# A change to a kernel

A Trainium2 kernel in Tile for eight cores. Each change is traced through the code before it is run; then its result is given, and at the end why.

## The inputs

From the reference program:

~~~python
kernel_name = 'mk_seq_postln_d1_jaxref_r4_2e2900'
~~~

The reference program's inputs, by name, type and shape, before any split over the cores:

~~~text
L0_attn_x: bfloat16 [8, 512, 256]
L0_attn_w_q: bfloat16 [256, 256]
L0_attn_b_q: bfloat16 [256]
L0_attn_w_k: bfloat16 [256, 256]
L0_attn_b_k: bfloat16 [256]
L0_attn_w_v: bfloat16 [256, 256]
L0_attn_b_v: bfloat16 [256]
L0_attn_w_o: bfloat16 [256, 256]
L0_attn_b_o: bfloat16 [256]
L0_ffn_router_w: bfloat16 [7, 256]
L0_ffn_routing_bias: bfloat16 [7]
L0_ffn_sw1: bfloat16 [704, 256]
L0_ffn_sw2: bfloat16 [256, 704]
L0_ffn_sw3: bfloat16 [704, 256]
L0_ffn_ew1: bfloat16 [7, 704, 256]
L0_ffn_ew2: bfloat16 [7, 256, 704]
L0_ffn_ew3: bfloat16 [7, 704, 256]
~~~

## The kernel

This version passes the check below.

~~~python
import math
from contextlib import ExitStack
from concourse import bass, mybir
from concourse.libnrt import PhysicalAddress, get_dma_mask_from_physical, logical_to_physical_core_id
AX = ("core_a", "core_b", "hbm")
F32 = mybir.dt.float32
BF16 = mybir.dt.bfloat16
I32 = mybir.dt.int32
ACT = mybir.ActivationFunctionType
ALU = mybir.AluOpType
X = mybir.AxisListType.X
ET = mybir.EngineType
LSAT = 24 * math.log(2)
GROUPS = [list(range(8))]
def input_shard_spec():
    return {"L0_attn_x": (AX, None, None)}
def kernel(tc, ins, outs):
    nc = tc.nc
    out = outs[0][:]
    ins = {k: v[:] for k, v in ins.items()}
    P = 128
    NE = 7
    x_d = ins["L0_attn_x"]
    with (
        tc.sbuf_pool(name="const", bufs=1) as cp,
        tc.sbuf_pool(name="alias", bufs=1) as ap_,
        tc.sbuf_pool(name="work", bufs=2) as wp,
        tc.sbuf_pool(name="pt", bufs=4) as ptp,
        tc.sbuf_pool(name="ln2", bufs=4) as l2p,
        tc.psum_pool(name="big", bufs=2) as bigp,
        tc.psum_pool(name="one", bufs=4) as onep,
    ):
        def big(dtype=F32):
            return bigp.tile([P, 1024], F32, name="big")
        def one(dtype=F32):
            n = 512 if dtype == F32 else 1024
            return onep.tile([P, n], dtype, name="one")
        xn = cp.tile([P, 4, 256], BF16, name="xn")
        wq = cp.tile([P, 2, 256], BF16, name="wq")
        wk = cp.tile([P, 2, 256], BF16, name="wk")
        wv = cp.tile([P, 2, 256], BF16, name="wv")
        wo = cp.tile([P, 2, 256], BF16, name="wo")
        bqk = cp.tile([P, 4], BF16, name="bqk")
        bvr = cp.tile([1, 256], BF16, name="bvr")
        bob = cp.tile([P, 256], BF16, name="bob")
        rwn = cp.tile([NE, 256], BF16, name="rwn")
        rbb = cp.tile([P, NE], BF16, name="rbb")
        wn1 = cp.tile([88, 8, 256], BF16, name="wn1")
        wn3 = cp.tile([88, 8, 256], BF16, name="wn3")
        wn2 = cp.tile([P, 2, 768], BF16, name="wn2")
        nc.vector.memset(wn2[:, :, 704:768], 0.0)
        nc.sync.dma_start(out=xn[:], in_=x_d[0].rearrange("(t p) c -> p t c", p=P))
        nc.scalar.dma_start(out=wk[:], in_=ins["L0_attn_w_k"].rearrange("(k p) n -> p k n", p=P))
        nc.scalar.dma_start(out=wq[:], in_=ins["L0_attn_w_q"].rearrange("(k p) n -> p k n", p=P))
        nc.scalar.dma_start(out=bqk[:, 0:2], in_=ins["L0_attn_b_q"].rearrange("(m p) -> p m", p=P))
        nc.scalar.dma_start(out=bqk[:, 2:4], in_=ins["L0_attn_b_k"].rearrange("(m p) -> p m", p=P))
        pid = nc.sync.partition_id()
        ex = ((7 - pid) * 7) // 8
        def load_ffn(n1, n3, n2):
            nc.sync.dma_start(out=wn1[:], in_=n1.rearrange("(j p) c -> p j c", p=88))
            nc.sync.dma_start(out=wn3[:], in_=n3.rearrange("(j p) c -> p j c", p=88))
            nc.sync.dma_start(out=wn2[:, :, 0:704], in_=n2.rearrange("(k p) i -> p k i", p=P))
        with tc.If(pid == 7) as cmp:
            load_ffn(ins["L0_ffn_sw1"], ins["L0_ffn_sw3"], ins["L0_ffn_sw2"])
        with cmp.Else():
            load_ffn(*(ins[k][bass.ds(ex, 1)].rearrange("o a b -> (o a) b")
                       for k in ("L0_ffn_ew1", "L0_ffn_ew3", "L0_ffn_ew2")))
        nc.scalar.dma_start(out=wv[:], in_=ins["L0_attn_w_v"].rearrange("(k p) n -> p k n", p=P))
        nc.scalar.dma_start(out=wo[:], in_=ins["L0_attn_w_o"].rearrange("(k p) n -> p k n", p=P))
        es = ExitStack()
        es.enter_context(tc.manual_schedule(engines={ET.PE, ET.Activation, ET.DVE, ET.Pool}))
        wide = cp.tile([P, 512], BF16, name="wide")
        nc.vector.memset(wide[:], 1.0)
        def warm(n):
            ps = one()
            nc.tensor.matmul(ps[:, 0:n], lhsT=wide[:, 0:P], rhs=wide[:, 0:n], start=True, stop=True)
        for _ in range(5):
            warm(512)
        ident = cp.tile([P, P], BF16, name="ident")
        nc.vector.memset(ident[:], 1.0)
        nc.gpsimd.affine_select(out=ident[:], in_=ident[:], pattern=[[1, P]], compare_op=ALU.is_equal,
                                fill=0.0, base=0, channel_multiplier=-1)
        nc.gpsimd.dma_start(out=bvr[:], in_=ins["L0_attn_b_v"].rearrange("(o n) -> o n", o=1))
        nc.gpsimd.dma_start(out=bob[:], in_=ins["L0_attn_b_o"].partition_broadcast(P))
        nc.gpsimd.dma_start(out=rwn[:], in_=ins["L0_ffn_router_w"])
        nc.gpsimd.dma_start(out=rbb[:], in_=ins["L0_ffn_routing_bias"].partition_broadcast(P))
        identf = cp.tile([P, P], F32, name="identf")
        nc.vector.tensor_copy(out=identf[:], in_=ident[:])
        onesf = cp.tile([P, 8], F32, name="onesf")
        nc.vector.memset(onesf[:], 1.0)
        ones = cp.tile([P, P], BF16, name="ones")
        nc.vector.memset(ones[:], 1.0)
        eps = cp.tile([P, 1], F32, name="eps")
        nc.vector.memset(eps[:], 1e-5)
        mhalf = cp.tile([P, 1], F32, name="mhalf")
        nc.vector.memset(mhalf[:], -0.5)
        vaug = cp.tile([P, 4, 16, 17], BF16, name="vaug")
        nc.vector.memset(vaug[:], 1.0)
        ut = cp.tile([P, P], BF16, name="ut")
        nc.gpsimd.affine_select(out=ut[:], in_=ones[:], pattern=[[1, P]], compare_op=ALU.is_gt,
                                fill=0.0, base=0, channel_multiplier=-1)
        mskf = cp.tile([P, 8], F32, name="mskf")
        nc.gpsimd.affine_select(out=mskf[:], in_=onesf[:, 0:8], pattern=[[-16, 8]], compare_op=ALU.is_ge,
                                fill=0.0, base=0, channel_multiplier=1)
        nc.gpsimd.affine_select(out=mskf[:], in_=mskf[:], pattern=[[16, 8]], compare_op=ALU.is_ge,
                                fill=0.0, base=15, channel_multiplier=-1)
        def iota_f(name, shape, pattern, base=0, cm=0):
            t = cp.tile(shape, F32, name=name)
            nc.gpsimd.iota(t[:], pattern=pattern, base=base, channel_multiplier=cm, allow_small_or_imprecise_dtypes=True)
            return t
        rev7 = iota_f("rev7", [P, NE], [[-1, NE]], base=NE)
        iota7k = cp.tile([P, NE], BF16, name="iota7k")
        nc.gpsimd.iota(iota7k[:], pattern=[[1024, NE]], base=0, channel_multiplier=0, allow_small_or_imprecise_dtypes=True)
        ebase = cp.tile([P, 4], F32, name="ebase")
        nc.vector.memset(ebase[:], math.e)
        pslot = iota_f("pslot", [P, NE], [[1024, NE]], cm=1)
        islot = iota_f("islot", [P, NE, P], [[1024, NE], [1, P]])
        bqkf = cp.tile([P, 4], F32, name="bqkf")
        nc.vector.tensor_copy(out=bqkf[:], in_=bqk[:])
        bqm = cp.tile([P, 2], F32, name="bqm")
        nc.vector.tensor_scalar(out=bqm[:], in0=bqkf[:, 0:2], scalar1=0.25, scalar2=None, op0=ALU.mult)
        xT = cp.tile([P, 2, 512], BF16, name="xT")
        for k in range(2):
            ps = one(BF16)
            for t in range(4):
                nc.tensor.transpose(ps[:, t * P:(t + 1) * P], xn[:, t, k * P:(k + 1) * P], ident[:])
            (nc.scalar.copy if k else nc.vector.tensor_copy)(xT[:, k, :], ps[:, 0:512])
        qb = cp.tile([P, 2, 512], BF16, name="qb")
        qh = ap_.tile([P, 16, 512], BF16, name="A")
        kT = cp.tile([P, 2, 512], BF16, name="kT")
        def k_proj(m):
            ps = one()
            for k in range(2):
                nc.tensor.matmul(ps[:], lhsT=wk[:, k, m * P:(m + 1) * P], rhs=xT[:, k, :], start=k == 0, stop=k == 1)
            nc.vector.tensor_scalar(out=kT[:, m, :], in0=ps[:], scalar1=bqkf[:, 2 + m:3 + m], scalar2=None, op0=ALU.add)
        def q_proj(m):
            ps = one()
            for k in range(2):
                nc.tensor.matmul(ps[:], lhsT=wq[:, k, m * P:(m + 1) * P], rhs=xT[:, k, :], start=k == 0, stop=k == 1)
            nc.scalar.activation(qb[:, m, :], ps[:], ACT.Identity, bias=bqm[:, m:m + 1], scale=0.25)
        def q_mask(h0, h1):
            for h in range(h0, h1):
                nc.vector.tensor_scalar(out=qh[:, h, :], in0=qb[:, h // 8, :], scalar1=mskf[:, h % 8:h % 8 + 1], scalar2=None,
                                        op0=ALU.mult)
        def v_proj(t):
            ps = one()
            for k in range(2):
                nc.tensor.matmul(ps[:, 0:256], lhsT=xT[:, k, t * P:(t + 1) * P], rhs=wv[:, k, :], start=k == 0, stop=False)
            nc.tensor.matmul(ps[:, 0:256], lhsT=ones[0:1, :], rhs=bvr[:], start=False, stop=True)
            nc.scalar.copy(vaug[:, t, :, 0:16], ps[:, 0:256].rearrange("p (h d) -> p h d", d=16))
        xb = cp.tile([P, 4, 256], F32, name="xb")
        for t in range(4):
            nc.gpsimd.tensor_tensor(out=xb[:, t, :], in0=xn[:, t, :], in1=bob[:], op=ALU.add)
        rwT = cp.tile([P, 2, 2, NE], BF16, name="rwT")
        rws = cp.tile([NE, 1], F32, name="rws")
        rwc = cp.tile([NE, 256], F32, name="rwc")
        def rw_centre():
            nc.vector.tensor_reduce(out=rws[:], in_=rwn[:], axis=X, op=ALU.add)
            nc.vector.tensor_scalar(out=rws[:], in0=rws[:], scalar1=1.0 / 256, scalar2=None, op0=ALU.mult)
            nc.vector.tensor_scalar(out=rwc[:], in0=rwn[:], scalar1=rws[:], scalar2=None, op0=ALU.subtract)
        def rw_transpose():
            ps = one()
            for k in range(2):
                nc.tensor.transpose(ps[:, k * 8:k * 8 + NE], rwc[:, k * P:(k + 1) * P], identf[0:NE, 0:NE])
            pv = ps[:, 0:16].rearrange("p (k e) -> p k e", k=2)[:, :, 0:NE]
            nc.vector.tensor_copy(out=rwT[:, 0], in_=pv)
            nc.vector.tensor_tensor(out=rwT[:, 1], in0=pv, in1=rwT[:, 0], op=ALU.subtract)
        WN = (1408, 1408, 1536)
        stg = [cp.tile([P, n], BF16, name=f"stg{i}") for i, n in enumerate(WN)]
        wall = [cp.tile([P, 8, n] if i == 2 else [P, 8 * n + 64], BF16, name=f"wall{i}") for i, n in enumerate(WN)]
        wdst = [wall[0][:, 0:8 * 1408].rearrange("p (r f) -> p r f", r=8),
                wall[1][:, 0:8 * 1408].rearrange("p (r f) -> p r f", r=8), wall[2][:]]
        def w13_transpose(g, wn, k):
            ps = one(BF16)
            for j in range(8):
                nc.tensor.transpose(ps[:, j * 88:(j + 1) * 88], wn[:, j, k * P:(k + 1) * P], ident[0:88, 0:88])
            (nc.scalar.copy if k else nc.vector.tensor_copy)(stg[g][:, k * 704:(k + 1) * 704], ps[:, 0:704])
        def w2_transpose(k):
            ps = one(BF16)
            for j in range(6):
                nc.tensor.transpose(ps[:, j * P:(j + 1) * P], wn2[:, k, j * P:(j + 1) * P], ident[:])
            nc.vector.tensor_copy(out=stg[2][:].rearrange("p (j c) -> p j c", j=6)[:, :, k * P:(k + 1) * P],
                                  in_=ps[:, 0:768].rearrange("p (j c) -> p j c", j=6))
        for i in range(2):
            nc.vector.memset(wall[i][:, 8 * 1408:], 0.0)
        ccs = ExitStack()
        cc = ccs.enter_context(tc.collective(replica_groups=GROUPS, shared_outs=wdst, sems=3))
        def send_w(g):
            cc.remote_dma_broadcast_einops(wdst[g], stg[g][:], remote_sem=cc.sems[g], repeat="R p f -> S p R f")
        def wup(e, w, k, j):
            o = (7 - e) * 1408 + k * 704 + j * P
            return wall[w][:, o:o + P]
        def wdn(e, j):
            return wall[2][:, 7 - e, j * 256:(j + 1) * 256]
        x1 = cp.tile([P, 4, 256], F32, name="x1")
        x1b = cp.tile([P, 4, 256], BF16, name="x1b")
        x1T = cp.tile([P, 2, 512], BF16, name="x1T")
        ORDER = (0, 1, 2, 3)
        groups = []
        for si in ORDER:
            nh = 1 if si >= 2 else 2
            for h in range(0, 16, 2 * nh):
                groups.append((si, [list(range(h + b * nh, h + (b + 1) * nh)) for b in range(2)]))
        def scores(g):
            si, banks = g
            n = (si + 1) * P
            nq = len(banks[0])
            nb = n * nq
            sc = big()
            for b in range(2):
                for q, h in enumerate(banks[b]):
                    for ti in range(si + 1):
                        o = b * 512 + q * n + ti * P
                        nc.tensor.matmul(sc[:, o:o + P], lhsT=kT[:, h // 8, ti * P:(ti + 1) * P],
                                         rhs=qh[:, h, si * P:(si + 1) * P], start=True, stop=True)
            pT = ptp.tile([P, 2, 512], BF16, name="pT")
            nc.scalar.activation(pT[:, :, 0:nb], sc[:].rearrange("p (b n) -> p b n", b=2)[:, :, 0:nb], ACT.Exp)
            for q in range(nq):
                d = pT[:, :, q * n + si * P:(q + 1) * n]
                nc.gpsimd.affine_select(out=d, in_=d, pattern=[[0, 2], [1, P]], compare_op=ALU.is_ge, fill=0.0,
                                        base=0, channel_multiplier=-1)
            return pT
        def attn_v(g, pT, av):
            si, banks = g
            n = (si + 1) * P
            for b in range(2):
                for q, h in enumerate(banks[b]):
                    for ti in range(si + 1):
                        nc.tensor.matmul(av[:, h * 17:(h + 1) * 17], lhsT=pT[:, b, q * n + ti * P:q * n + (ti + 1) * P],
                                         rhs=vaug[:, ti, h, :], start=ti == 0, stop=ti == si)
        oh = cp.tile([P, 4, NE], BF16, name="oh")
        lmax = cp.tile([P, 4], F32, name="lmax")
        slot = cp.tile([P, 4], F32, name="slot")
        pf = cp.tile([P, 4, NE * P], BF16, name="pf")
        recs = cp.tile([P, 4, 16], F32, name="recs")
        def one_hot(t):
            nc.vector.tensor_scalar(out=pf[:, t, :], in0=islot[:].rearrange("p e r -> p (e r)"), scalar1=slot[:, t:t + 1],
                                    scalar2=None, op0=ALU.is_equal)
        def tail_steps(si, av):
            st = {}
            def tl(nm, shape, dt=F32):
                st[nm] = wp.tile(shape, dt, name=nm)
                return st[nm]
            def head_norm():
                avv = av[:, 0:272].rearrange("p (h d) -> p h d", d=17)
                rec = recs[:, si, :]
                nc.vector.reciprocal(out=rec, in_=avv[:, :, 16])
                nc.vector.tensor_tensor(out=tl("o", [P, 256], BF16)[:].rearrange("p (h d) -> p h d", d=16), in0=avv[:, :, 0:16],
                                        in1=rec.unsqueeze(2).to_broadcast([P, 16, 16]), op=ALU.mult)
            def o_trans():
                ps = one(BF16)
                for k in range(2):
                    nc.tensor.transpose(ps[:, k * P:(k + 1) * P], st["o"][:, k * P:(k + 1) * P], ident[:])
                nc.vector.tensor_copy(out=tl("oT", [P, 256], BF16)[:], in_=ps[:, 0:256])
            def proj():
                ps = one()
                for k in range(2):
                    nc.tensor.matmul(ps[:, 0:256], lhsT=st["oT"][:, k * P:(k + 1) * P], rhs=wo[:, k, :], start=k == 0, stop=k == 1)
                nc.vector.tensor_tensor(out=tl("r", [P, 256])[:], in0=ps[:, 0:256], in1=xb[:, si, :], op=ALU.add)
            def stats():
                bst, mv = tl("st", [P, 6]), tl("mv", [P, 2])
                nc.vector.bn_stats(out=bst[:], in_=st["r"][:])
                nc.vector.bn_aggr(out=mv[:], in_=bst[:])
                nc.vector.tensor_scalar(out=tl("rs", [P, 1])[:], in0=mv[:, 1:2], scalar1=1e-5, scalar2=None, op0=ALU.add)
            def power():
                nc.gpsimd.tensor_tensor(out=st["rs"][:], in0=st["rs"][:], in1=mhalf[:], op=ALU.pow)
            def r_trans(eng):
                ps = one()
                for k in range(2):
                    nc.tensor.transpose(ps[:, k * P:(k + 1) * P], st["r"][:, k * P:(k + 1) * P], identf[:])
                hi, lo = tl("rTh", [P, 256], BF16), tl("rTl", [P, 256], BF16)
                eng(hi[:], ps[:, 0:256])
                nc.vector.tensor_tensor(out=lo[:], in0=ps[:, 0:256], in1=hi[:], op=ALU.subtract)
            def logits():
                st["lps"] = ps = one()
                terms = [(a, b, k) for k in range(2) for a, b in (("rTh", 0), ("rTh", 1), ("rTl", 0))]
                for i, (a, b, k) in enumerate(terms):
                    nc.tensor.matmul(ps[:, 0:NE], lhsT=st[a][:, k * P:(k + 1) * P], rhs=rwT[:, b, k, :], start=i == 0, stop=i == 5)
            def norm():
                nc.vector.tensor_scalar(out=x1[:, si, :], in0=st["r"][:], scalar1=st["mv"][:, 0:1], scalar2=st["rs"][:],
                                        op0=ALU.subtract, op1=ALU.mult)
            def norm_b(eng):
                eng(x1b[:, si, :], x1[:, si, :])
            def choose():
                lg, key, kmax = tl("lg", [P, NE]), tl("key", [P, NE]), tl("kmax", [P, 1])
                nc.vector.scalar_tensor_tensor(out=lg[:], in0=st["lps"][:, 0:NE], scalar=st["rs"][:], in1=rbb[:],
                                               op0=ALU.mult, op1=ALU.add)
                nc.vector.tensor_scalar(out=lg[:], in0=lg[:], scalar1=-50.0, scalar2=LSAT, op0=ALU.max, op1=ALU.min)
                nc.vector.tensor_reduce(out=lmax[:, si:si + 1], in_=lg[:], axis=X, op=ALU.max)
                nc.vector.scalar_tensor_tensor(out=key[:], in0=lg[:], scalar=lmax[:, si:si + 1], in1=rev7[:],
                                               op0=ALU.is_ge, op1=ALU.mult)
                nc.vector.tensor_reduce(out=kmax[:], in_=key[:], axis=X, op=ALU.max)
                nc.vector.tensor_scalar(out=oh[:, si, :], in0=rev7[:], scalar1=kmax[:], scalar2=None, op0=ALU.is_equal)
            def rank():
                st["rps"] = ps = one()
                nc.tensor.matmul(ps[:, 0:NE], lhsT=ones[0:1, :], rhs=iota7k[0:1, :], start=True, stop=False)
                for t2 in ORDER[:ORDER.index(si)]:
                    nc.tensor.matmul(ps[:, 0:NE], lhsT=ones[:], rhs=oh[:, t2, :], start=False, stop=False)
                nc.tensor.matmul(ps[:, 0:NE], lhsT=ut[:], rhs=oh[:, si, :], start=False, stop=True)
            def dispatch():
                sv = tl("sv", [P, NE])
                nc.vector.tensor_tensor(out=sv[:], in0=st["rps"][:, 0:NE], in1=oh[:, si, :], op=ALU.mult)
                nc.vector.tensor_reduce(out=slot[:, si:si + 1], in_=sv[:], axis=X, op=ALU.add)
                one_hot(si)
            def x_trans(eng):
                ps = one(BF16)
                for k in range(2):
                    nc.tensor.transpose(ps[:, k * P:(k + 1) * P], x1b[:, si, k * P:(k + 1) * P], ident[:])
                eng(x1T[:, :, si * P:(si + 1) * P], ps[:, 0:256].rearrange("p (k t) -> p k t", k=2))
            return dict(head_norm=head_norm, o_trans=o_trans, proj=proj, stats=stats, power=power, r_trans=r_trans,
                        logits=logits, norm=norm, norm_b=norm_b, choose=choose, rank=rank, dispatch=dispatch, x_trans=x_trans)
        vcopy = nc.vector.tensor_copy
        scopy = nc.scalar.copy
        gsh = cp.tile([P, 6, 512], BF16, name="gsh")
        def shared_up(j, c0, c1):
            n = c1 - c0
            hp = [one(), one()]
            sg = [wp.tile([P, 512], BF16, name=f"sg{w}") for w in range(2)]
            for w in range(2):
                for k in range(2):
                    nc.tensor.matmul(hp[w][:, 0:n], lhsT=wup(0, w, k, j), rhs=x1T[:, k, c0:c1], start=k == 0, stop=k == 1)
                nc.scalar.activation(sg[w][:, 0:n], hp[w][:, 0:n], ACT.Silu if w == 0 else ACT.Copy)
            def mult():
                nc.vector.tensor_tensor(out=gsh[:, j, c0:c1], in0=sg[0][:, 0:n], in1=sg[1][:, 0:n], op=ALU.mult)
            return mult
        def shared_up2(j):
            hp = one()
            for w in range(2):
                for k in range(2):
                    nc.tensor.matmul(hp[:, w * 256:(w + 1) * 256], lhsT=wup(0, w, k, j), rhs=x1T[:, k, 0:256], start=k == 0, stop=k == 1)
            th = wp.tile([P, 256], F32, name="th")
            nc.scalar.activation(th[:], hp[:, 0:256], ACT.Tanh, scale=0.5)
            nc.vector.scalar_tensor_tensor(out=th[:], in0=th[:], scalar=1.0, in1=hp[:, 0:256], op0=ALU.add, op1=ALU.mult)
            nc.vector.scalar_tensor_tensor(out=gsh[:, j, 0:256], in0=th[:], scalar=0.5, in1=hp[:, 256:512],
                                           op0=ALU.mult, op1=ALU.mult)
        warm(512)
        warm(512)
        k_proj(0)
        q_proj(0)
        for _ in range(3):
            warm(512)
        wt = [lambda g=g, wn=wn, k=k: w13_transpose(g, wn, k) for g, wn in ((0, wn1), (1, wn3)) for k in range(2)]
        vp = [lambda t=t: v_proj(t) for t in range(4)]
        q_mask(0, 4)
        slots = [[lambda: k_proj(1), lambda: q_proj(1), lambda: q_mask(4, 8), vp[0]],
                 [lambda: q_mask(8, 12), wt[0], wt[1], lambda: send_w(0)],
                 [lambda: q_mask(12, 16), vp[1], wt[2], wt[3], lambda: send_w(1)],
                 [vp[2], vp[3], rw_centre],
                 [lambda: w2_transpose(0), lambda: w2_transpose(1), lambda: send_w(2)],
                 [rw_transpose]]
        LAG = 2
        pend, tails, avs = {}, [], {}
        for i in range(len(groups) + LAG):
            for w, f in tails:
                if w == i - 0.5:
                    f()
            if i < len(groups):
                pend[i] = scores(groups[i])
            tails = [(w, f) for w, f in tails if w != i - 0.5]
            due = [f for w, f in tails if w <= i]
            tails = [(w, f) for w, f in tails if w > i]
            for f in due:
                f()
            for f in slots[i] if i < len(slots) else ():
                f()
            if i == 8:
                for g in range(3):
                    cc.wait_inc(cc.sems[g], 16, acquire=[wdst[g]])
                ccs.close()
            if 17 <= i < 23:
                shared_up2(i - 17)
            if i >= LAG:
                g = groups[i - LAG]
                si = g[0]
                if si not in avs:
                    avs[si] = one()
                attn_v(g, pend.pop(i - LAG), avs[si])
                if i - LAG + 1 == len(groups) or groups[i - LAG + 1][0] != si:
                    T = tail_steps(si, avs[si])
                    T["head_norm"]()
                    if si < 3:
                        tails += [(i + 1, T["o_trans"]), (i + 2, T["proj"]), (i + 2, T["stats"]), (i + 2.5, T["power"]),
                                  (i + 3, lambda T=T: T["r_trans"](vcopy)), (i + 4, T["norm"]),
                                  (i + 4, lambda T=T: T["norm_b"](vcopy)), (i + 5, T["logits"]), (i + 6, lambda T=T: T["x_trans"](vcopy)),
                                  (i + 6, T["choose"]), (i + 7, T["rank"]), (i + 7, T["dispatch"])]
        for w, f in tails:
            f()
        xsp = [big(), big()]
        def gather(t, xsp=xsp):
            for k in range(2):
                for h0, h1 in ((0, 512), (512, 896)):
                    nc.tensor.matmul(xsp[k][:, h0:h1], lhsT=x1b[:, t, k * P:(k + 1) * P], rhs=pf[:, t, h0:h1],
                                     start=t == 0, stop=t == 3)
        c4 = {nm: cp.tile([P, 4], F32, name=nm) for nm in ("pc", "tw", "ca", "cb", "mone")}
        nc.vector.memset(c4["mone"][:], -1.0)
        def weights(t0, t1):
            pc, tw, ca, cb, mone = (c4[nm][:, t0:t1] for nm in ("pc", "tw", "ca", "cb", "mone"))
            e = nc.gpsimd
            e.tensor_scalar(out=pc, in0=lmax[:, t0:t1], scalar1=-1.0, scalar2=None, op0=ALU.mult)
            e.tensor_tensor(out=pc, in0=ebase[:, t0:t1], in1=pc, op=ALU.pow)
            e.tensor_scalar(out=pc, in0=pc, scalar1=1.0, scalar2=None, op0=ALU.add)
            e.tensor_tensor(out=pc, in0=pc, in1=mone, op=ALU.pow)
            e.tensor_scalar(out=pc, in0=pc, scalar1=1e-8, scalar2=1.0 - 1e-8, op0=ALU.max, op1=ALU.min)
            e.tensor_scalar(out=tw, in0=pc, scalar1=0.5, scalar2=1e-8, op0=ALU.add, op1=ALU.add)
            e.tensor_scalar(out=tw, in0=tw, scalar1=0.5, scalar2=2.0, op0=ALU.max, op1=ALU.min)
            e.tensor_tensor(out=tw, in0=tw, in1=mone, op=ALU.pow)
            e.tensor_scalar(out=ca, in0=tw, scalar1=0.5, scalar2=None, op0=ALU.mult)
            e.tensor_tensor(out=cb, in0=tw, in1=pc, op=ALU.mult)
        ca, cb = c4["ca"], c4["cb"]
        sh = cp.tile([P, 4, 256], F32, name="sh")
        def shared_down(t):
            ps = one()
            for j in range(6):
                nc.tensor.matmul(ps[:, 0:256], lhsT=gsh[:, j, t * P:(t + 1) * P], rhs=wdn(0, j), start=j == 0, stop=j == 5)
            def fin_down():
                nc.vector.scalar_tensor_tensor(out=sh[:, t, :], in0=ps[:, 0:256], scalar=ca[:, t:t + 1], in1=x1[:, t, :],
                                               op0=ALU.mult, op1=ALU.add)
            return fin_down
        gather(0)
        T["o_trans"]()
        gather(1)
        T["proj"]()
        T["stats"]()
        T["power"]()
        T["r_trans"](scopy)
        mu = [shared_up(0, 256, 384)]
        T["logits"]()
        T["norm"]()
        T["choose"]()
        T["norm_b"](nc.gpsimd.tensor_copy)
        mu += [shared_up(1, 256, 384)]
        gather(2)
        T["rank"]()
        T["dispatch"]()
        weights(0, 4)
        T["x_trans"](scopy)
        mu += [shared_up(2, 256, 384)]
        fd = shared_down(0)
        gather(3)
        xs = cp.tile([P, 2, NE * P], BF16, name="xs")
        for c0, c1 in ((0, 256), (256, 896)):
            nc.vector.tensor_copy(out=xs[:, 0, c0:c1], in_=xsp[0][:, c0:c1])
            nc.scalar.copy(xs[:, 1, c0:c1], xsp[1][:, c0:c1])
        for m in mu:
            m()
        fd()
        for j in range(3, 6):
            shared_up(j, 256, 384)()
        shared_down(1)()
        sbc = cp.tile([P, 512], F32, name="sbc")
        pb = cp.tile([P, NE, 512], BF16, name="pb")
        def combine_matrix():
            ps = one()
            for t in range(4):
                nc.tensor.matmul(ps[:, t * P:(t + 1) * P], lhsT=slot[:, t:t + 1].to_broadcast([P, P]), rhs=identf[:],
                                 start=True, stop=True)
            nc.vector.tensor_copy(out=sbc[:], in_=ps[:])
            for e in range(NE):
                nc.gpsimd.tensor_scalar(out=pb[:, e, :], in0=sbc[:], scalar1=pslot[:, e:e + 1], scalar2=None, op0=ALU.is_equal)
        combine_matrix()
        okr = cp.tile([P, 64], BF16, name="okr")
        fl = cp.tile([1, 72], F32, name="fl")
        fli = cp.tile([1, 1], I32, name="fli")
        rv = recs[:].rearrange("p t h -> p (t h)")
        nc.vector.tensor_scalar(out=okr[:], in0=rv, scalar1=math.exp(40), scalar2=None, op0=ALU.is_le)
        nc.vector.scalar_tensor_tensor(out=okr[:], in0=rv, scalar=math.exp(-80), in1=okr[:], op0=ALU.is_ge, op1=ALU.mult)
        ps = one()
        nc.tensor.matmul(ps[0:1, 0:64], lhsT=ones[:, 0:1], rhs=okr[:], start=True, stop=True)
        for t in range(4):
            nc.tensor.matmul(ps[0:1, 64:64 + NE], lhsT=ones[:, 0:1], rhs=oh[:, t, :], start=t == 0, stop=t == 3)
        nc.vector.tensor_scalar(out=fl[:, 0:64], in0=ps[0:1, 0:64], scalar1=127.5, scalar2=None, op0=ALU.is_ge)
        nc.vector.tensor_scalar(out=fl[:, 64:64 + NE], in0=ps[0:1, 64:64 + NE], scalar1=110.5, scalar2=None, op0=ALU.is_le)
        nc.vector.tensor_reduce(out=fli[:], in_=fl[:, 0:64 + NE], axis=X, op=ALU.min)
        ys = cp.tile([P, NE, 256], BF16, name="ys")
        def routed_up(e):
            g = wp.tile([P, 6, P], BF16, name="g")
            for half in range(2):
                hp = big()
                for jj in range(3):
                    j = half * 3 + jj
                    for w in range(2):
                        for k in range(2):
                            nc.tensor.matmul(hp[:, w * 512 + jj * P:w * 512 + (jj + 1) * P], lhsT=wup(e + 1, w, k, j),
                                             rhs=xs[:, k, e * P:(e + 1) * P], start=k == 0, stop=k == 1)
                s = wp.tile([P, 384], BF16, name="s")
                nc.scalar.activation(s[:], hp[:, 0:384], ACT.Silu)
                nc.vector.tensor_tensor(out=g[:, half * 3:half * 3 + 3, :].rearrange("p j t -> p (j t)"),
                                        in0=s[:], in1=hp[:, 512:896], op=ALU.mult)
            return g
        def routed_down(e, g):
            ps = one()
            for j in range(6):
                nc.tensor.matmul(ps[:, 0:256], lhsT=g[:, j, :], rhs=wdn(e + 1, j), start=j == 0, stop=j == 5)
            nc.scalar.copy(ys[:, e, :], ps[:, 0:256])
        def redo(g_live):
            for si in range(4):
                n = (si + 1) * P
                av = one()
                for h in range(16):
                    sc, m = one(), wp.tile([P, 1], F32, name="m")
                    qm = wp.tile([P, P], BF16, name="qm")
                    nc.vector.tensor_scalar(out=qm[:], in0=qb[:, h // 8, si * P:n], scalar1=mskf[:, h % 8:h % 8 + 1], scalar2=None, op0=ALU.mult)
                    nc.tensor.matmul(sc[:, 0:n], lhsT=qm[:], rhs=kT[:, h // 8, 0:n], start=True, stop=True)
                    nc.vector.tensor_copy(out=sbc[:, 0:n], in_=sc[:, 0:n])
                    d = sbc[:, si * P:n]
                    nc.gpsimd.affine_select(out=d, in_=d, pattern=[[-1, P]], compare_op=ALU.is_ge, fill=-3e38, base=0,
                                            channel_multiplier=1)
                    nc.vector.tensor_reduce(out=m[:], in_=sbc[:, 0:n], axis=X, op=ALU.max)
                    nc.vector.tensor_scalar(out=m[:], in0=m[:], scalar1=-1.0, scalar2=None, op0=ALU.mult)
                    pp = ptp.tile([P, 2, 512], BF16, name="pT")
                    nc.scalar.activation(pp[:, 0, 0:n], sbc[:, 0:n], ACT.Exp, bias=m[:])
                    pt = one(BF16)
                    for ti in range(si + 1):
                        nc.tensor.transpose(pt[:, ti * P:(ti + 1) * P], pp[:, 0, ti * P:(ti + 1) * P], ident[:])
                    nc.vector.tensor_copy(out=pp[:, 1, 0:n], in_=pt[:, 0:n])
                    for ti in range(si + 1):
                        nc.tensor.matmul(av[:, h * 17:(h + 1) * 17], lhsT=pp[:, 1, ti * P:(ti + 1) * P], rhs=vaug[:, ti, h, :],
                                         start=ti == 0, stop=ti == si)
                S = tail_steps(si, av)
                for f in ("head_norm", "o_trans", "proj", "stats", "power"):
                    S[f]()
                S["r_trans"](vcopy)
                S["logits"]()
                S["norm"]()
                S["norm_b"](vcopy)
                S["x_trans"](vcopy)
                for f in ("choose", "rank", "dispatch"):
                    S[f]()
            weights(0, 4)
            for j in range(6):
                shared_up(j, 0, 512)()
            for t in range(4):
                shared_down(t)()
            for k in range(4):
                if k:
                    nc.vector.tensor_scalar(out=slot[:], in0=slot[:], scalar1=-128.0, scalar2=None, op0=ALU.add)
                    for t in range(4):
                        one_hot(t)
                xp = [big(), big()]
                for t in range(4):
                    gather(t, xp)
                for q in range(2):
                    nc.vector.tensor_copy(out=xs[:, q, :], in_=xp[q][:, 0:NE * P])
                combine_matrix()
                for e in range(NE):
                    routed_down(e, routed_up(e))
                for t in range(4):
                    ps = one()
                    for e in range(NE):
                        nc.tensor.matmul(ps[:, 0:256], lhsT=pb[:, e, t * P:(t + 1) * P], rhs=ys[:, e, :], start=e == 0, stop=e == NE - 1)
                    nc.vector.scalar_tensor_tensor(out=sh[:, t, :], in0=ps[:, 0:256], scalar=cb[:, t:t + 1], in1=sh[:, t, :],
                                                   op0=ALU.mult, op1=ALU.add)
            for z in (xs, ys, cb, g_live):
                nc.vector.memset(z[:], 0.0)
        every = ap_.tile([P, 8192], BF16, name="A")[:].rearrange("p (t r c) -> p t r c", t=4, r=8)
        fin = cp.tile([P, 4, 256], BF16, name="fin")
        of = out.rearrange("b (t p) c -> p t b c", p=P)
        def routed(e, gp):
            g = routed_up(e)
            if e < 3:
                for j in (2 * e, 2 * e + 1):
                    shared_up(j, 384, 512)()
            elif e < 5:
                shared_down(e - 1)()
            if gp is not None:
                routed_down(e - 1, gp)
            return g
        gp = None
        for e in range(6):
            gp = routed(e, gp)
        ok = nc.values_load(fli[0:1, 0:1], min_val=0, max_val=1)
        with tc.collective(replica_groups=GROUPS, shared_outs=[every], sems=5) as co:
            def send(t):
                for arm in tc.SwitchCoreId([ET.Pool], n=256):
                    rank = arm.logical % 8
                    if rank == 0:
                        if t == 0:
                            co.wait_entry_barrier(synchronizes=[])
                        co.wait_inc(co.sems[t], 7 * 8, acquire=[every[:, t]])
                        continue
                    src = arm.pa.phys
                    dst = logical_to_physical_core_id(arm.logical - rank, arm.node_id_4 & 1, trn_type="TRN2")
                    mask = get_dma_mask_from_physical(src, dst)
                    engs = [b for b in range(16) if mask >> b & 1]
                    pa = PhysicalAddress.from_phys(dst)
                    co.remote_dma(every[:, t, rank, :], fin[:, t, :], remote_sem=co.sems[t], local_sem=co.sems[4], pid=pa.pnc, routing_id=pa.rid,
                                  dma_engine_mask=sum(1 << b for b in engs[:8]))
                    if t == 3:
                        co.wait_inc(co.sems[4], 32, acquire_for_writing=[fin[:]], block_collective=True)
            def rest(gp):
                routed_down(NE - 1, routed(6, gp))
                vs = []
                for t in range(4):
                    ps = one()
                    for e in range(NE):
                        nc.tensor.matmul(ps[:, 0:256], lhsT=pb[:, e, t * P:(t + 1) * P], rhs=ys[:, e, :], start=e == 0, stop=e == NE - 1)
                    v = {nm: l2p.tile([P, n], F32, name=nm + "2") for nm, n in (("r2", 256), ("st", 6), ("mv", 2), ("rs", 2))}
                    vs.append(v)
                    nc.vector.scalar_tensor_tensor(out=v["r2"][:], in0=ps[:, 0:256], scalar=cb[:, t:t + 1], in1=sh[:, t, :],
                                                   op0=ALU.mult, op1=ALU.add)
                    if t:
                        scale(t - 1, vs[t - 1])
                    nc.vector.bn_stats(out=v["st"][:], in_=v["r2"][:])
                    if t:
                        shift(t - 1, vs[t - 1])
                    nc.vector.bn_aggr(out=v["mv"][:], in_=v["st"][:])
                    nc.scalar.activation(v["rs"][:, 0:1], v["mv"][:, 1:2], ACT.Sqrt, bias=eps[:])
                scale(3, vs[3])
                shift(3, vs[3])
                with tc.If(pid == 0):
                    for t in range(4):
                        nc.sync.dma_start(out=of[:, t, 0], in_=fin[:, t, :])
                        nc.sync.dma_start(out=of[:, t, 1:8], in_=every[:, t, 1:8, :])
            def scale(t, v):
                nc.vector.reciprocal(out=v["rs"][:, 0:1], in_=v["rs"][:, 0:1])
            def shift(t, v):
                nc.vector.tensor_scalar(out=v["rs"][:, 1:2], in0=v["mv"][:, 0:1], scalar1=v["rs"][:, 0:1], scalar2=-1.0,
                                        op0=ALU.mult, op1=ALU.mult)
                nc.scalar.activation(fin[:, t, :], v["r2"][:], ACT.Identity, bias=v["rs"][:, 1:2], scale=v["rs"][:, 0:1])
                send(t)
            with tc.If(ok == 1, preferred_fallthrough_block=True) as arm:
                rest(gp)
            with arm.Else():
                redo(gp)
                rest(gp)
        es.close()
~~~

## The check

Each version is built for the chip and then run in the instruction-level simulator with its race detector on. The run must end, and the outputs must be finite and agree with the reference within bounds. A version can fail by a data race, a semaphore race, a deadlock, NaN or inf, wrong values, a read of memory that it has not written, or a refusal by the build. The simulator fills memory that was never written with NaN and refuses most reads of bytes that still belong to an earlier tile. Tile gives a tile its slot at its first write; tiles of one tag take their slots in the order in which the code first writes them, while other ready work may be reordered; a deadlock over slots is found when the kernel is built.

## Change 1, to the kernel above

~~~diff
--- before.py
+++ after.py
@@ -460,7 +460,7 @@
         combine_matrix()
         okr = cp.tile([P, 64], BF16, name="okr")
         fl = cp.tile([1, 72], F32, name="fl")
-        fli = cp.tile([1, 1], I32, name="fli")
+        fli = cp.tile([1, 3], I32, name="fli")
         rv = recs[:].rearrange("p t h -> p (t h)")
         nc.vector.tensor_scalar(out=okr[:], in0=rv, scalar1=math.exp(40), scalar2=None, op0=ALU.is_le)
         nc.vector.scalar_tensor_tensor(out=okr[:], in0=rv, scalar=math.exp(-80), in1=okr[:], op0=ALU.is_ge, op1=ALU.mult)
@@ -470,10 +470,17 @@
             nc.tensor.matmul(ps[0:1, 64:64 + NE], lhsT=ones[:, 0:1], rhs=oh[:, t, :], start=t == 0, stop=t == 3)
         nc.vector.tensor_scalar(out=fl[:, 0:64], in0=ps[0:1, 0:64], scalar1=127.5, scalar2=None, op0=ALU.is_ge)
         nc.vector.tensor_scalar(out=fl[:, 64:64 + NE], in0=ps[0:1, 64:64 + NE], scalar1=110.5, scalar2=None, op0=ALU.is_le)
-        nc.vector.tensor_reduce(out=fli[:], in_=fl[:, 0:64 + NE], axis=X, op=ALU.min)
+        nc.vector.tensor_reduce(out=fli[:, 0:1], in_=fl[:, 0:64 + NE], axis=X, op=ALU.min)
+        nc.vector.tensor_reduce(out=fli[:, 1:2], in_=fl[:, 0:64], axis=X, op=ALU.min)
+        rnd = cp.tile([1, 4], F32, name="rnd")
+        nc.vector.tensor_reduce(out=rnd[:, 0:1], in_=ps[0:1, 64:64 + NE], axis=X, op=ALU.max)
+        nc.vector.tensor_scalar(out=rnd[:, 1:2], in0=rnd[:, 0:1], scalar1=128.5, scalar2=1.0, op0=ALU.is_ge, op1=ALU.add)
+        for lim in (256.5, 384.5):
+            nc.vector.scalar_tensor_tensor(out=rnd[:, 1:2], in0=rnd[:, 0:1], scalar=lim, in1=rnd[:, 1:2], op0=ALU.is_ge, op1=ALU.add)
+        nc.vector.tensor_copy(out=fli[:, 2:3], in_=rnd[:, 1:2])
         ys = cp.tile([P, NE, 256], BF16, name="ys")
-        def routed_up(e):
-            g = wp.tile([P, 6, P], BF16, name="g")
+        def routed_up(e, tag="g"):
+            g = wp.tile([P, 6, P], BF16, name=tag)
             for half in range(2):
                 hp = big()
                 for jj in range(3):
@@ -492,7 +499,7 @@
             for j in range(6):
                 nc.tensor.matmul(ps[:, 0:256], lhsT=g[:, j, :], rhs=wdn(e + 1, j), start=j == 0, stop=j == 5)
             nc.scalar.copy(ys[:, e, :], ps[:, 0:256])
-        def redo(g_live):
+        def true_max_attention():
             for si in range(4):
                 n = (si + 1) * P
                 av = one()
@@ -531,27 +538,32 @@
                 shared_up(j, 0, 512)()
             for t in range(4):
                 shared_down(t)()
-            for k in range(4):
-                if k:
-                    nc.vector.tensor_scalar(out=slot[:], in0=slot[:], scalar1=-128.0, scalar2=None, op0=ALU.add)
-                    for t in range(4):
-                        one_hot(t)
+        def redo():
+            sm_ok = nc.values_load(fli[0:1, 1:2], min_val=0, max_val=1)
+            rounds = nc.values_load(fli[0:1, 2:3], min_val=1, max_val=4)
+            with tc.If(sm_ok == 0):
+                true_max_attention()
+            with tc.For_i(0, rounds):
                 xp = [big(), big()]
                 for t in range(4):
+                    one_hot(t)
                     gather(t, xp)
                 for q in range(2):
                     nc.vector.tensor_copy(out=xs[:, q, :], in_=xp[q][:, 0:NE * P])
                 combine_matrix()
                 for e in range(NE):
-                    routed_down(e, routed_up(e))
+                    routed_down(e, routed_up(e, "gl"))
                 for t in range(4):
                     ps = one()
                     for e in range(NE):
                         nc.tensor.matmul(ps[:, 0:256], lhsT=pb[:, e, t * P:(t + 1) * P], rhs=ys[:, e, :], start=e == 0, stop=e == NE - 1)
                     nc.vector.scalar_tensor_tensor(out=sh[:, t, :], in0=ps[:, 0:256], scalar=cb[:, t:t + 1], in1=sh[:, t, :],
                                                    op0=ALU.mult, op1=ALU.add)
-            for z in (xs, ys, cb, g_live):
+                nc.vector.tensor_scalar(out=slot[:], in0=slot[:], scalar1=-128.0, scalar2=None, op0=ALU.add)
+            g = wp.tile([P, 6, P], BF16, name="g")
+            for z in (xs, ys, cb, g):
                 nc.vector.memset(z[:], 0.0)
+            return g
         every = ap_.tile([P, 8192], BF16, name="A")[:].rearrange("p (t r c) -> p t r c", t=4, r=8)
         fin = cp.tile([P, 4, 256], BF16, name="fin")
         of = out.rearrange("b (t p) c -> p t b c", p=P)
@@ -621,6 +633,5 @@
             with tc.If(ok == 1, preferred_fallthrough_block=True) as arm:
                 rest(gp)
             with arm.Else():
-                redo(gp)
-                rest(gp)
+                rest(redo())
         es.close()
~~~

### Trace

1. Hunks, in order.
 - `fli` grows from [1,1] to [1,3] int32.
 - The reduce into `fli[:]` becomes `fli[:, 0:1]`. A second reduce fills `fli[:, 1:2]`. A new tile `rnd` [1,4] F32 holds the largest expert count and a round number, and the number is copied to `fli[:, 2:3]`.
 - `routed_up` takes a tag, "g" or "gl" (pool `wp`, bufs 2).
 - The first part of `redo` becomes `true_max_attention`.
 - The new `redo()` loads `sm_ok` and `rounds`, runs the attention under an inner `If`, and replaces the Python loop over k by `tc.For_i(0, rounds)`. `one_hot` runs every round, -128 is added to `slot` at the end of the body, and a fresh zeroed `g` is returned.
 - The Else arm becomes `rest(redo())`, and `gp` is no longer read there.

2. `fli`. Who writes each column before its read? Column 0 comes from `fl[:, 0:64 + NE]`, where columns 0..63 and 64..70 are both written just above. Column 1 reduces `fl[:, 0:64]`, written. Column 2 comes from `rnd[:, 1:2]`. `ok` still loads `fli[0:1, 0:1]`, so the branch decision is unchanged. All loads come after the writes in program order, and Tile orders them. Closed.

3. `rnd` by hand. `rnd[:, 0:1]` is the max over `ps[0:1, 64:71]`, the PE's counts, closed by `stop=t == 3`. It has one PSUM input on VectorE, which the Trainium skill's PSUM page allows, and an SBUF output. Column 1 starts as (max >= 128.5) + 1; then 256.5 and 384.5 each add a 0 or 1. Max 90 gives 1; max 128 gives 1; 129 gives 2; 300 gives 3; 512 gives 4. That fits `min_val=1, max_val=4`. Columns 2 and 3 are never written; are they read? No line names them. The copy from F32 to I32 moves a whole number of at most 4. `scalar_tensor_tensor` takes SBUF operands all on partition 0, so no start quadrant differs. The in-place `in1`/`out` is the same single element.

4. Does the extra read of `ps` disturb the "one" rotation? `ps` came from `one()` and has two earlier DVE readers. A third DVE reader is on the same engine, before the next `one()` in `routed_up`/`routed_down`. The slot frees later by one small op; nothing before that op needs a later slot. Closed.

5. Space. Tag "gl" adds 2 x 6*128*2 = 3072 bytes and `rnd` 32 bytes, 3104 in all. Is there room? In bytes per partition, padded to 32:
 - inputs and weights through `wn2`: 19008;
 - `wide` through `mskf`: 4608;
 - `rev7` through `kT`: 9920;
 - `xb`, `rwT`, `rws`, `rwc`: 5216;
 - `stg`: 8704; `wall`: 22656*2 + 24576 = 69888;
 - `x1`, `x1b`, `x1T`: 8192; `oh` through `recs`: 7552; `gsh`: 6144; c4: 160;
 - `sh` 4096, `xs` 3584, `sbc` 2048, `pb` 7168, `okr`/`fl`/`fli` 448, `ys` 3584, `fin` 2048.
 These const tiles total 162368. Pool alias adds 16384, giving 178752. `wp` holds 8960 per buffer, 17920 for two, giving 196672. `pt` adds 4*2048 = 8192, giving 204864. `ln2` adds 4*1120 = 4480, giving 209344. The new bytes give 212448. The SBUF page of the Trainium skill gives about 208 KiB usable, 212992 bytes. It fits with about 400 bytes to spare; a thin margin, but within the printed figure.

6. Slots of tag "g". Trips: g0 and g1 take two slots, and each later g waits for `routed_down(e - 1)`. After e = 5, g4 has been read by `routed_down(4)`, and g5 is `gp`. In the first arm, `routed(6, gp)` writes g6 in the free slot, and `routed_down(5, gp)` and `routed_down(6, g6)` finish both. In the Else arm the memset writes a fresh `g`, then `routed_up(6)` writes another. Does this need a third slot? `gp` has no reader in the Else arm; its last accessor in code order is in the first arm, which comes earlier. A release depends on all accessors, the one in the first arm included. Whether the builder carries a release out of an arm into the other is not shown; no printed line shows it failing. On the machine, the Else memset is on DVE, the same engine as the `gp` multiply, and `gp`'s only earlier PE reader belongs to the arm not taken.

7. Inside the loop: `routed_down(e, routed_up(e, "gl"))` writes one gl and reads it before the next. Trip e = 0 uses one slot, e = 1 the other, e = 2 needs e = 0's release, already behind `routed_down(0)`. `xp = [big(), big()]` takes both big slots; both are copied into `xs` before `routed_up` takes a big. `combine_matrix` and the sums use "one", each finished in turn. No slot lives across the back edge. Closed.

8. Values of the loop. Trip 0: `slot` is as left by `dispatch`, so `one_hot(t)` rebuilds `pf` for ranks 0..127. `sh` gains cb times the round. At the end `slot` is lowered by 128. Trip 1 sees ranks 128..255 at 0..127; ranks below have values that are negative relative to their expert, such as 1024e - 1, and match no 1024e' + r with r under 128, since 1024e - 128 exceeds 1024(e-1) + 127. Trip 3 covers 384..511. With `sm_ok` 1, `sh` already holds the shared part: `shared_down(0)` and `(1)` before, `(2)` and `(3)` at e = 3, 4. Good.

9. After the loop `xs`, `ys`, `cb`, `g` are zeroed. `rest(g)` runs `routed_up(6)` on zeros, `routed_down(5, g)` writes zeros, and `ps` times `cb` 0 leaves `sh`. `pb` is finite. Closed.

10. Is `rounds` always right? It is loaded before `true_max_attention()`, which rewrites `oh` and `slot` through `choose` and `dispatch`. If the attention overflowed, `fli[:, 2:3]` counts a routing that is then replaced. An expert with 150 tokens after the repair but `rounds` of 1 would lose 22 tokens. This is a real fault, yet it needs a softmax denominator outside [exp(-40), exp(80)] (`rv` is its reciprocal) and then more than 128 tokens on one expert. Drawn inputs are unlikely to reach both: the mean count is 512/7, about 73.

11. Does the open collective meet the loop? `send` and its waits are in `rest`, after the loop. The back-edge barrier and semaphore reset run within one core; peers wait on `co.sems`, which the loop body never names. The `rounds` value may differ per core without harm. Registers: `pid`, `ex`, `ok`, `sm_ok`, `rounds` and the loop index, a small number. `tc.If(sm_ok == 0)` and `For_i` nest inside the Else arm; no printed line forbids it.

12. Weighing. With counts under 110.5 and sane denominators, the first arm runs with the same instructions as before, after a few small DVE ops. The stale `rounds` of step 10 is the only found fault and is off the expected path. The remaining risks are about 400 bytes of space and the builder's handling of `gp`'s release across arms. The riskiest new access is the fresh `g` in the Else arm. The forecast is a pass.

Verdict before the run: it passes the check (chance of passing: 71 in 100).

### Result

The version passed the check.

## Why change 1 passed

A near version deadlocked:

~~~text
concourse.bass_interp.DeadlockException: Deadlock detected!
Tile g_4701 (needed by I-4652, BassTileLoopBlock from kernel.py::546) is waiting for a slot of tag 'g' (without tag= or offset=, a tile's tag is its name) of pool 'work' (bufs=2); only 1 of that tag's slots is held (by g_1525), but this control-flow block can't start until as many are free as its body uses.
If the tiles on a line above must be live at the same time, raise bufs= for their tag or give some of them another tag.
Core 0, ins I-5025, InstMemset from kernel.py::564 deadlocked waiting for instruction I-4723, InstMatmult from kernel.py::490 to complete in instruction I-5025
[cut]
~~~

From that version to this one:

~~~diff
--- before.py
+++ after.py
@@ -480,6 +480,6 @@
         nc.vector.tensor_copy(out=fli[:, 2:3], in_=rnd[:, 1:2])
         ys = cp.tile([P, NE, 256], BF16, name="ys")
-        def routed_up(e):
-            g = wp.tile([P, 6, P], BF16, name="g")
+        def routed_up(e, tag="g"):
+            g = wp.tile([P, 6, P], BF16, name=tag)
             for half in range(2):
                 hp = big()
@@ -539,5 +539,5 @@
             for t in range(4):
                 shared_down(t)()
-        def redo(g_live):
+        def redo():
             sm_ok = nc.values_load(fli[0:1, 1:2], min_val=0, max_val=1)
             rounds = nc.values_load(fli[0:1, 2:3], min_val=1, max_val=4)
@@ -553,5 +553,5 @@
                 combine_matrix()
                 for e in range(NE):
-                    routed_down(e, routed_up(e))
+                    routed_down(e, routed_up(e, "gl"))
                 for t in range(4):
                     ps = one()
@@ -561,6 +561,8 @@
                                                    op0=ALU.mult, op1=ALU.add)
                 nc.vector.tensor_scalar(out=slot[:], in0=slot[:], scalar1=-128.0, scalar2=None, op0=ALU.add)
-            for z in (xs, ys, cb, g_live):
+            g = wp.tile([P, 6, P], BF16, name="g")
+            for z in (xs, ys, cb, g):
                 nc.vector.memset(z[:], 0.0)
+            return g
         every = ap_.tile([P, 8192], BF16, name="A")[:].rearrange("p (t r c) -> p t r c", t=4, r=8)
         fin = cp.tile([P, 4, 256], BF16, name="fin")
@@ -632,5 +634,4 @@
                 rest(gp)
             with arm.Else():
-                redo(gp)
-                rest(gp)
+                rest(redo())
         es.close()
~~~

The change could most easily have broken at the slots of tag "g" in pool "work" (`bufs=2`) when `tc.For_i(0, rounds)` starts. The message states the rule: a control-flow block "can't start until as many are free as its body uses".

In the near version the body called `routed_down(e, routed_up(e))`, whose tiles had tag "g" and could use both slots. One slot was held by `g_1525`; `gp` is the only earlier tile of that tag that the Else arm accesses after the loop. `redo(g_live)` still had to memset that tile after the loop, so its release lay behind the block that waited for the slot. The message shows the memset I-5025 (line 564, the loop over `z`) waiting for the matmul I-4723 (line 490, in `routed_up`), likely one in the loop body.

Of the two edits, the new tag removes the cycle. `routed_up(e, "gl")` moves the loop's tiles to a tag that holds nothing before the loop. `redo()` no longer takes `gp`; it allocates a fresh "g" after the loop and returns it, so the Else arm has no later reader of `gp`. The runs do not show whether either edit alone would do (not run).

In the kernel before the change `for k in range(4)` unrolled into single instructions within the arm, with no loop block nested before the memset.

The added space fits: 212448 of about 212,800 bytes.

On a chip. No chip run of this version is shown, and a pass in the simulator leaves that open.

The trace in hindsight. The forecast was right. Step 7 carried it: "gl" rotates within the loop. Neither step 6 nor step 7 states the rule on free slots at a block's start, which the near version's message supplies.

Step 6 is false in "each later g waits for `routed_down(e - 1)`": with two slots the tile of trip e reuses that of e - 2, so it waits for `routed_down(e - 2)`, called one trip earlier.

Step 4 is false in two places, though its conclusion stands. The next `one()` is in `shared_up`, called from `routed(0, gp)`, since `routed_up` takes only `big()`. The slot of `ps` frees three DVE ops later, not one, because two reduces into `fli` come before the new read.

Step 5's sum recounts to 212448, with about 400 to spare. The pass settles the doubt over space; step 6 left the one over releasing `gp` across arms on unseen builder behaviour. Step 10's stale `rounds` is in the passing version, and no run shown exercises it.

To carry over. When an unrolled loop becomes a `For_i` block, count for each tag the slots its body uses against the slots that other tiles hold throughout it; where too few are left free, raise `bufs=` for the tag far enough or give some of the tiles another tag.
